# Four stacked graph-attention layers over batched 128-node graphs

A Trainium2 kernel in Tile, and a series of changes to it. Each change is traced through the code, then its result is given.

The kernel runs in three phases over `NB` graphs: phase one builds `hT` and the statistics of pairwise differences, phase two scores pairs and fills `yT`, and phase three runs the layers' attention in groups of `GC` graphs. In phase three each group is a Python generator; a new one starts every `APART` steps, and each step advances every running group by one `next`, older groups first. A group takes 63 calls, numbered here from 0, so call k of group g falls on step `APART` * g + k. TensorE writes the eight `ps` banks of PSUM, VectorE and ScalarE move results into SBUF tags such as `tr2`, `tr4`, `vals`, `xh`, `sel` and `xs`, and the sync queue loads, into `adj` among others, and stores. Data dependencies order the engines, a tile gets its slot at its first write, and tiles of one tag are first written in code order.

## The inputs

The reference program's inputs, by name, type and shape:

~~~text
x: float32 [128, 128, 128]
adj: int32 [128, 128, 128]
L0_gnn_W1: float32 [64, 128]
L0_gnn_b1: float32 [64]
L0_gnn_g1: float32 [64]
L0_gnn_be1: float32 [64]
L0_gnn_W2: float32 [1, 64]
L0_gnn_b2: float32 [1]
L0_gnn_Wg: float32 [128, 128]
L0_gnn_bg: float32 [128]
L0_gnn_gg: float32 [128]
L0_gnn_beg: float32 [128]
L0_gnn_Wt: float32 [128, 256]
L0_gnn_bt: float32 [128]
L1_gnn_W1: float32 [8, 128, 32]
L1_gnn_a1: float32 [8, 64]
L1_gnn_W2: float32 [256, 128]
L1_gnn_a2: float32 [256]
L2_gnn_a1: float32 [128, 1]
L2_gnn_a2: float32 [128, 1]
L3_gnn_a: float32 [128, 128, 8]
L3_gnn_qw: float32 [128, 128]
L3_gnn_qb: float32 [128]
L3_gnn_kw: float32 [128, 128]
L3_gnn_kb: float32 [128]
L3_gnn_vw: float32 [128, 128]
L3_gnn_vb: float32 [128]
L3_gnn_pw: float32 [128, 128]
L3_gnn_pb: float32 [128]
~~~

## The kernel

This version passes the check below.

~~~python
from contextlib import ExitStack
import concourse.bass as bass
import concourse.tile as tile
from concourse import mybir
from concourse.masks import make_identity
from concourse._compat import with_exitstack
F32 = mybir.dt.float32
I32 = mybir.dt.int32
AF = mybir.ActivationFunctionType
ALU = mybir.AluOpType
AX = mybir.AxisListType
PSUM = bass.MemoryType.PSUM
P = 128
EPS = 1e-5
NEG = -9000000000000000.0
BS = 16
HB = BS // 2
NK = P // BS
GB = 4
GC = 2
NH, DH = 8, 32
NT = 8
APART = 16
def bcast(ap, pos, n):
    dims = [list(d) for d in ap.ap]
    return bass.AP(tensor=ap.tensor, offset=ap.offset, ap=dims[:pos] + [[0, n]] + dims[pos:])
@with_exitstack
def kernel_body(ctx: ExitStack, tc: tile.TileContext, x, adj, w, out):
    nc = tc.nc
    NB = x.shape[0]
    x_t = x.rearrange("b n c -> n b c")
    adj_t = adj.rearrange("b n m -> n b m")
    out_t = out.rearrange("b n c -> n b c")
    const = ctx.enter_context(tc.tile_pool(name="const", bufs=1))
    def cst(name, shape, dtype=F32):
        return const.tile(shape, dtype, tag=name, name=name)
    ident = cst("ident", [P, P])
    make_identity(nc, ident)
    nhalf = cst("nhalf", [P, GB])
    nc.vector.memset(nhalf, -0.5)
    ones_row = cst("ones_row", [1, P])
    nc.vector.memset(ones_row, 1.0)
    def column(name, ap, twice=False):
        t = cst(name, [P, 1])
        n = ap.shape[0]
        src = ap.rearrange("(c o) -> c o", o=1)
        nc.sync.dma_start(t[0:n], src)
        if twice:
            nc.sync.dma_start(t[n : 2 * n], src)
        return t
    b1 = column("b1", w["L0_gnn_b1"], True)
    g1 = column("g1", w["L0_gnn_g1"], True)
    be1 = column("be1", w["L0_gnn_be1"], True)
    bg = column("bg", w["L0_gnn_bg"])
    gg = column("gg", w["L0_gnn_gg"])
    beg = column("beg", w["L0_gnn_beg"])
    qb = column("qb", w["L3_gnn_qb"])
    kb = column("kb", w["L3_gnn_kb"])
    w_slide = cst("w_slide", [P, 55])
    nc.vector.memset(w_slide, 0.0)
    w2_col = w["L0_gnn_W2"].rearrange("u o -> o u")
    nc.sync.dma_start(w_slide[0:64, 23:24], w2_col)
    nc.sync.dma_start(w_slide[64:128, 31:32], w2_col)
    w1T = cst("w1T", [P, 64])
    wgT = cst("wgT", [P, P])
    wtT = cst("wtT", [P, 2, P])
    qwT = cst("qwT", [P, P])
    kwT = cst("kwT", [P, P])
    vwT = cst("vwT", [P, P])
    pwT = cst("pwT", [P, P])
    w1c = cst("w1c", [P, NH, DH])
    f1w = cst("f1w", [P, NH])
    f2bc = cst("f2bc", [P, NH, P])
    w2c = cst("w2c", [P, 2, P])
    g1bc = cst("g1bc", [P, 2, P])
    g2bc = cst("g2bc", [P, 2, P])
    a1bc = cst("a1bc", [P, P])
    a2bc = cst("a2bc", [P, P])
    aT = cst("aT", [P, NT, P])
    bt_row = cst("bt_row", [1, P])
    vb_row = cst("vb_row", [1, P])
    pb_row = cst("pb_row", [1, P])
    b2_row = cst("b2_row", [1, P])
    half_upper = cst("half_upper", [P, P])
    q_avg = cst("q_avg", [P, P])
    with tc.tile_pool(name="wload", bufs=2) as wl, tc.tile_pool(
        name="wps", bufs=2, space=PSUM
    ) as wps:
        def transposed(dst, src):
            n = src.shape[0]
            raw = wl.tile([P, P], F32, tag="raw", name="raw")
            nc.sync.dma_start(raw[0:n, :], src)
            pt = wps.tile([P, P], F32, tag="pt", name="pt")
            nc.tensor.transpose(pt[:, 0:n], raw[0:n, :], ident[0:n, 0:n])
            nc.scalar.copy(dst, pt[:, 0:n])
        transposed(w1T, w["L0_gnn_W1"])
        transposed(wgT, w["L0_gnn_Wg"])
        for s in range(2):
            transposed(wtT[:, s, :], w["L0_gnn_Wt"][:, s * P : (s + 1) * P])
        transposed(qwT, w["L3_gnn_qw"])
        transposed(kwT, w["L3_gnn_kw"])
        transposed(vwT, w["L3_gnn_vw"])
        transposed(pwT, w["L3_gnn_pw"])
        nc.sync.dma_start(w1c, w["L1_gnn_W1"].rearrange("h f d -> f h d"))
        a1b = wl.tile([P, NH, 2 * DH], F32, tag="a1b", name="a1b")
        nc.sync.dma_start(a1b, bcast(w["L1_gnn_a1"], 0, P))
        prod = wl.tile([P, NH, DH], F32, tag="prod", name="prod")
        nc.vector.tensor_tensor(prod, w1c, a1b[:, :, 0:DH], ALU.mult)
        nc.vector.tensor_reduce(f1w, prod, AX.X, ALU.add)
        prod = wl.tile([P, NH, DH], F32, tag="prod", name="prod")
        nc.vector.tensor_tensor(prod, w1c, a1b[:, :, DH : 2 * DH], ALU.mult)
        f2w = wl.tile([P, NH], F32, tag="f2w", name="f2w")
        nc.vector.tensor_reduce(f2w, prod, AX.X, ALU.add)
        nc.vector.tensor_copy(f2bc, bcast(f2w, 2, P))
        nc.sync.dma_start(w2c, w["L1_gnn_W2"].rearrange("(s k) c -> k s c", k=P))
        a2b = wl.tile([P, 2, P], F32, tag="a2b", name="a2b")
        nc.sync.dma_start(a2b, bcast(w["L1_gnn_a2"].rearrange("(s c) -> s c", s=2), 0, P))
        for s, dst in ((0, g1bc), (1, g2bc)):
            prod2 = wl.tile([P, 2, P], F32, tag="prod2", name="prod2")
            nc.vector.tensor_tensor(prod2, w2c, bcast(a2b[:, s, :], 1, 2), ALU.mult)
            gw = wl.tile([P, 2], F32, tag="gw", name="gw")
            nc.vector.tensor_reduce(gw, prod2, AX.X, ALU.add)
            nc.vector.tensor_copy(dst, bcast(gw, 2, P))
        for src, dst in ((w["L2_gnn_a1"], a1bc), (w["L2_gnn_a2"], a2bc)):
            acol = wl.tile([P, 1], F32, tag="acol", name="acol")
            nc.sync.dma_start(acol, src)
            nc.vector.tensor_copy(dst, acol.to_broadcast([P, P]))
        araw = wl.tile([P, P, NT], F32, tag="araw", name="araw", bufs=1)
        nc.sync.dma_start(araw, w["L3_gnn_a"])
        nc.vector.tensor_copy(aT, araw.rearrange("d e t -> d t e"))
        for src, dst in (
            (w["L0_gnn_bt"], bt_row),
            (w["L3_gnn_vb"], vb_row),
            (w["L3_gnn_pb"], pb_row),
        ):
            nc.sync.dma_start(dst, src.rearrange("(o c) -> o c", o=1))
        b2s = wl.tile([1, 1], F32, tag="b2s", name="b2s")
        nc.sync.dma_start(b2s, w["L0_gnn_b2"].rearrange("(o c) -> o c", o=1))
        nc.vector.tensor_copy(b2_row, b2s.to_broadcast([1, P]))
        nc.gpsimd.memset(half_upper, 1.0)
        nc.gpsimd.affine_select(
            out=half_upper, in_=half_upper, compare_op=ALU.is_ge, fill=0.0, base=0,
            pattern=[[1, P]], channel_multiplier=-1,
        )
        hid = wl.tile([P, P], F32, tag="raw", name="hid")
        nc.vector.tensor_scalar(hid, ident, 0.5, None, ALU.mult)
        nc.vector.tensor_tensor(half_upper, half_upper, hid, ALU.subtract)
        for s in range(2):
            nc.vector.tensor_tensor(
                q_avg[:, s * 64 : s * 64 + 64], hid[:, 0:64], hid[:, 64:128], ALU.add
            )
    y_pool = ctx.enter_context(tc.tile_pool(name="y_pool", bufs=1))
    yT = y_pool.tile([P, NB, P], F32, tag="yT", name="yT")
    y_mv = y_pool.tile([P, NB // GB, 2], F32, tag="y_mv", name="y_mv")
    y_sc = cst("y_sc", [P, 1])
    y_bi = cst("y_bi", [P, 1])
    def normalised(pool, xt, G):
        s6 = pool.tile([P, G, 6], F32, tag="ln_s6", name="ln_s6")
        mv = pool.tile([P, G, 2], F32, tag="ln_mv", name="ln_mv")
        for g in range(G):
            nc.vector.bn_stats(s6[:, g, :], xt[:, g, :])
            nc.vector.bn_aggr(mv[:, g, :], s6[:, g, :])
        ve = pool.tile([P, G], F32, tag="ln_ve", name="ln_ve")
        nc.vector.tensor_scalar(ve, mv[:, :, 1], EPS, None, ALU.add)
        rs = pool.tile([P, G], F32, tag="ln_rs", name="ln_rs")
        nc.gpsimd.tensor_tensor(rs, ve, nhalf[:, 0:G], ALU.pow)
        xn = pool.tile([P, G, P], F32, tag="ln_xn", name="ln_xn")
        for g in range(G):
            nc.vector.tensor_scalar(
                xn[:, g, :], xt[:, g, :], mv[:, g, 0:1], rs[:, g : g + 1], ALU.subtract, ALU.mult
            )
        return xn
    def mean_var(pool, groups, pairs, pooled=None):
        def total(values, tag):
            acc = pool.tile([P, 1], F32, tag=tag, name=tag)
            for i, (wt, v) in enumerate(values):
                s = pool.tile([P, 1], F32, tag="mv_s", name="mv_s")
                nc.vector.tensor_reduce(s, v, AX.X, ALU.add)
                if i == 0:
                    nc.vector.tensor_scalar(acc, s, wt, None, ALU.mult)
                else:
                    nc.vector.scalar_tensor_tensor(acc, s, wt, acc, ALU.mult, ALU.add)
            if pooled is None:
                return acc
            pq = pooled.tile([P, 1], F32, tag="pt", name="mv_ps")
            nc.tensor.matmul(pq, q_avg, acc, start=True, stop=True)
            res = pool.tile([P, 1], F32, tag=tag + "q", name=tag + "q")
            nc.vector.tensor_copy(res, pq)
            return res
        mean = total([(wt, m) for wt, m, _ in groups], "mv_m")
        spread = []
        for wt, m, v in groups:
            dev = pool.tile([P, pairs], F32, tag="mv_dev", name="mv_dev")
            nc.vector.tensor_scalar(dev, m, mean, None, ALU.subtract)
            nc.vector.tensor_tensor(dev, dev, dev, ALU.mult)
            nc.vector.tensor_tensor(dev, dev, v, ALU.add)
            spread.append((wt, dev))
        return mean, total(spread, "mv_v")
    def affine(pool, sc, bi, mean, var, bias, gain, shift):
        ve = pool.tile([P, 1], F32, tag="af_ve", name="af_ve")
        nc.vector.tensor_scalar(ve, var, EPS, None, ALU.add)
        rs = pool.tile([P, 1], F32, tag="af_rs", name="af_rs")
        nc.gpsimd.tensor_tensor(rs, ve, nhalf[:, 0:1], ALU.pow)
        nc.vector.tensor_tensor(sc, rs, gain, ALU.mult)
        if bias is None:
            off = pool.tile([P, 1], F32, tag="af_off", name="af_off")
            nc.vector.tensor_scalar(off, mean, -1.0, None, ALU.mult)
        else:
            mb = pool.tile([P, 1], F32, tag="af_mb", name="af_mb")
            nc.vector.tensor_tensor(mb, mean, bias, ALU.add)
            off = pool.tile([P, 1], F32, tag="af_off", name="af_off")
            nc.vector.tensor_tensor(off, bias, mb, ALU.subtract)
        nc.vector.scalar_tensor_tensor(bi, off, sc, shift, ALU.mult, ALU.add)
    with tc.tile_pool(name="h_pool", bufs=1) as h_pool:
        hT = h_pool.tile([P, NB, P], F32, tag="hT", name="hT")
        h_sc = h_pool.tile([P, 1], F32, tag="h_sc", name="h_sc")
        h_bi = h_pool.tile([P, 1], F32, tag="h_bi", name="h_bi")
        def pair_block(dpool, ppool, b, k):
            i0, n = BS * k, P - BS * k
            d = dpool.tile([P, BS * P], F32, tag="d", name="d")
            dv = d[:, 0 : BS * n].rearrange("p (i j) -> p i j", i=BS)
            hb = hT[:, b, :]
            nc.vector.tensor_tensor(
                dv, bcast(hb[:, i0:P], 1, BS), bcast(hb[:, i0 : i0 + BS], 2, n), ALU.subtract
            )
            nc.scalar.activation(dv, dv, AF.Abs)
            ni = HB // 2 if n * HB > 512 else HB
            ph = ppool.tile([P, 2, 512], F32, tag="ph", name="ph")
            for s in range(HB // ni):
                for a in range(2):
                    r0 = HB * a + ni * s
                    nc.tensor.matmul(
                        ph[64 * a : 64 * a + 64, s, 0 : ni * n], w1T, dv[:, r0 : r0 + ni, :],
                        start=True, stop=True,
                    )
            return ph, n, ni
        blocks = [(b, k) for b in range(NB) for k in range(NK)]
        with tc.tile_pool(name="a2", bufs=2) as a2, tc.tile_pool(
            name="a_d", bufs=3
        ) as a_d, tc.tile_pool(name="a_ph", bufs=3, space=PSUM) as a_ph, tc.tile_pool(
            name="a_ps", bufs=2, space=PSUM
        ) as a_ps:
            st = a2.tile([P, 4, NB], F32, tag="st", name="st", bufs=1)
            def load_norm(g):
                b0 = g * GB
                xg = a2.tile([P, GB, P], F32, tag="xg", name="xg")
                nc.sync.dma_start(xg, x_t[:, b0 : b0 + GB, :])
                xn = normalised(a2, xg, GB)
                pt = a_ps.tile([P, GB, P], F32, tag="pt", name="pt")
                for i in range(GB):
                    nc.tensor.transpose(pt[:, i, :], xn[:, i, :], ident)
                nc.scalar.activation(hT[:, b0 : b0 + GB, :], pt, AF.Relu)
            stats = {}
            n_once = NK
            n_twice = sum(2 if (P - BS * k) * HB > 512 else 1 for k in range(NK - 1))
            def block_stats(b, k, ph, n, ni):
                if k == 0:
                    stats["once"] = a2.tile([P, n_once, 6], F32, tag="once", name="once")
                    stats["twice"] = a2.tile([P, n_twice, 6], F32, tag="twice", name="twice")
                    stats["n"] = 0
                once, twice = stats["once"], stats["twice"]
                ns = HB // ni
                v = ph[:, 0:ns, 0 : ni * n].rearrange("p s (i j) -> p s i j", j=n)
                for s in range(ns):
                    if n > BS:
                        nc.vector.bn_stats(twice[:, stats["n"], :], v[:, s, :, BS:n])
                        stats["n"] += 1
                nc.vector.bn_stats(
                    once[:, k, :], v[:, :, :, 0:BS] if ns > 1 else v[:, 0, :, 0:BS]
                )
                if k == NK - 1:
                    mv = a2.tile([P, 4], F32, tag="mv", name="mv")
                    nc.vector.bn_aggr(mv[:, 0:2], once.rearrange("p a b -> p (a b)"))
                    nc.vector.bn_aggr(mv[:, 2:4], twice.rearrange("p a b -> p (a b)"))
                    nc.vector.tensor_copy(st[:, :, b], mv)
            load_norm(0)
            ahead = pair_block(a_d, a_ph, *blocks[0])
            for i, (b, k) in enumerate(blocks):
                if k == NK // 2 and b % GB == GB // 2 and b // GB + 1 < NB // GB:
                    load_norm(b // GB + 1)
                now = ahead
                if i + 1 < len(blocks):
                    ahead = pair_block(a_d, a_ph, *blocks[i + 1])
                block_stats(b, k, *now)
            share = BS / P
            mean, var = mean_var(
                a2,
                [
                    (share / NB, st[:, 0, :], st[:, 1, :]),
                    ((1.0 - share) / NB, st[:, 2, :], st[:, 3, :]),
                ],
                NB,
                a_ps,
            )
            affine(a2, h_sc, h_bi, mean, var, b1, g1, be1)
        with tc.tile_pool(name="b2", bufs=2) as b2p, tc.tile_pool(
            name="b_d", bufs=2
        ) as b_d, tc.tile_pool(name="b_ph", bufs=2, space=PSUM) as b_ph, tc.tile_pool(
            name="b_s", bufs=2, space=PSUM
        ) as b_s, tc.tile_pool(name="b_ps", bufs=2, space=PSUM) as b_ps:
            uppers = []
            for i in range(2):
                u = b2p.tile([P, GB, P], F32, tag=f"u{i}", name=f"u{i}", bufs=1)
                nc.gpsimd.memset(u, 0.0)
                uppers.append(u)
            scores = {}
            adjs = {}
            def block_scores(b, k, ph, n, ni):
                ns = HB // ni
                zs = b2p.tile([P, HB * P], F32, tag="zs", name="zs")
                zv = zs[:, 0 : HB * n]
                nc.scalar.activation(
                    zv.rearrange("p (s e) -> p s e", s=ns), ph[:, 0:ns, 0 : ni * n],
                    AF.Identity, bias=h_bi, scale=h_sc,
                )
                nc.vector.scalar_tensor_tensor(zv, zv, 0.01, zv, ALU.mult, ALU.max)
                if k == 0:
                    scores[b] = b_s.tile([P, P], F32, tag="sc", name="sc")
                sc = scores[b]
                q = BS * k // 32 * 32
                for r in range(HB):
                    t = BS * k - q + r
                    nc.tensor.matmul(
                        sc[q : q + 32, BS * k : P], w_slide[:, 23 - t : 55 - t],
                        zv[:, r * n : (r + 1) * n],
                        start=BS * k == q and r == 0,
                        stop=BS * (k + 1) == q + 32 and r == HB - 1,
                    )
                if k == NK - 1:
                    u = uppers[b // GB % 2]
                    for q in range(0, P, 32):
                        nc.vector.tensor_tensor(
                            u[q : q + 32, b % GB, q:P], sc[q : q + 32, q:P],
                            half_upper[q : q + 32, q:P], ALU.mult,
                        )
                    del scores[b]
            def attention(g):
                b0 = g * GB
                u = uppers[g % 2]
                flat = "p g j -> p (g j)"
                pz = b_ps.tile([P, GB, P], F32, tag="pb", name="pz")
                for i in range(GB):
                    nc.tensor.matmul(pz[:, i, :], hT[:, b0 + i, :], wgT, start=True, stop=True)
                zg = b2p.tile([P, GB, P], F32, tag="zg", name="zg")
                nc.scalar.copy(zg, pz)
                yield
                negm = b2p.tile([P, GB, P], F32, tag="negm", name="negm")
                nc.vector.tensor_scalar(negm, adjs.pop(g), 0, NEG, ALU.is_le, ALU.mult)
                yield
                pl = b_ps.tile([P, GB, P], F32, tag="pb", name="pl")
                plf = pl.rearrange(flat)
                nc.tensor.matmul(plf, ident, u.rearrange(flat), start=True, stop=False)
                for i in range(GB):
                    nc.tensor.matmul(pl[:, i, :], u[:, i, :], ident, start=False, stop=False)
                nc.tensor.matmul(pl, ones_row, bcast(b2_row, 1, GB), start=False, stop=False)
                nc.tensor.matmul(plf, ident, negm.rearrange(flat), start=False, stop=True)
                yield
                mx = b2p.tile([P, GB], F32, tag="mx", name="mx")
                nc.vector.tensor_reduce(mx, pl, AX.X, ALU.max)
                e = b2p.tile([P, GB, P], F32, tag="e", name="e")
                nc.vector.tensor_tensor(e, pl, bcast(mx, 2, P), ALU.subtract)
                yield
                nc.scalar.activation(e, e, AF.Exp)
                yield
                sm = b2p.tile([P, GB], F32, tag="sm", name="sm")
                nc.vector.tensor_reduce(sm, e, AX.X, ALU.add)
                ri = b2p.tile([P, GB], F32, tag="ri", name="ri")
                nc.vector.reciprocal(ri, sm)
                nc.vector.tensor_tensor(e, e, bcast(ri, 2, P), ALU.mult)
                yield
                pt = b_ps.tile([P, GB, P], F32, tag="pb", name="pt")
                for i in range(GB):
                    nc.tensor.transpose(pt[:, i, :], e[:, i, :], ident)
                yield
                eT = b2p.tile([P, GB, P], F32, tag="eT", name="eT")
                nc.scalar.copy(eT, pt)
                yield
                py = b_ps.tile([P, GB, P], F32, tag="pb", name="py")
                for i in range(GB):
                    nc.tensor.matmul(py[:, i, :], zg[:, i, :], eT[:, i, :], start=True, stop=True)
                yield
                nc.scalar.activation(yT[:, b0 : b0 + GB, :], py, AF.Identity, bias=bg)
                yield
                y6 = b2p.tile([P, GB, 6], F32, tag="y6", name="y6")
                for i in range(GB):
                    nc.vector.bn_stats(y6[:, i, :], yT[:, b0 + i, :])
                nc.vector.bn_aggr(y_mv[:, g, :], y6.rearrange("p a b -> p (a b)"))
            tail = iter(())
            ahead = pair_block(b_d, b_ph, *blocks[0])
            for i, (b, k) in enumerate(blocks):
                if k == 0 and b % GB == 0:
                    adjs[b // GB] = b2p.tile([P, GB, P], I32, tag="adj", name="adj")
                    nc.sync.dma_start(adjs[b // GB], adj_t[:, b : b + GB, :])
                now = ahead
                if i + 1 < len(blocks):
                    ahead = pair_block(b_d, b_ph, *blocks[i + 1])
                block_scores(b, k, *now)
                next(tail, None)
                if k == NK - 1 and b % GB == GB - 1:
                    tail = attention(b // GB)
            for _ in tail:
                pass
            n_parts = NB // GB
            mean, var = mean_var(
                b2p, [(1.0 / n_parts, y_mv[:, :, 0], y_mv[:, :, 1])], n_parts
            )
            affine(b2p, y_sc, y_bi, mean, var, None, gg, beg)
        with tc.tile_pool(name="c2", bufs=2) as c2, tc.tile_pool(name="c3", bufs=3) as c3, tc.tile_pool(
            name="c6", bufs=6
        ) as c6, tc.tile_pool(name="c_ps", bufs=8, space=PSUM) as c_ps:
            flat = "p g j -> p (g j)"
            def psum(name, m=GC):
                return c_ps.tile([P, m, P], F32, tag="ps", name=name)
            def short(m, name, dtype=F32):
                return c2.tile(
                    [P, m, P], dtype, tag=f"tr{m}", name=name, bufs=8 if m == GC else 5
                )
            def transposed_relu(xn):
                pt = psum("pt")
                for g in range(GC):
                    nc.tensor.transpose(pt[:, g, :], xn[:, g, :], ident)
                t = c2.tile([P, GC, P], F32, tag="hT", name="hTc", bufs=3)
                nc.scalar.activation(t, pt, AF.Relu)
                return t
            def exponentials(l, m):
                mx = c3.tile([P, m], F32, tag=f"mx{m}", name="mx")
                nc.vector.tensor_reduce(mx, l, AX.X, ALU.max)
                nc.vector.tensor_tensor(l, l, bcast(mx, 2, P), ALU.subtract)
                nc.scalar.activation(l, l, AF.Exp)
            def leaky(z, m, slope):
                zc = short(m, "zc")
                nc.scalar.copy(zc, z)
                l = short(m, "l")
                nc.vector.scalar_tensor_tensor(
                    l.rearrange(flat), z.rearrange(flat), slope, zc.rearrange(flat),
                    ALU.mult, ALU.max,
                )
                return l
            def transposes(e, m):
                pt = psum("pt", m)
                for g in range(m):
                    nc.tensor.transpose(pt[:, g, :], e[:, g, :], ident)
                eT = short(m, "eT")
                nc.scalar.copy(eT, pt)
                return eT
            def reciprocal_sums(e):
                sm = c3.tile([P, GC], F32, tag="sm", name="sm")
                nc.vector.tensor_reduce(sm, e, AX.X, ALU.add)
                ri = c3.tile([P, GC], F32, tag="ri", name="ri")
                nc.vector.reciprocal(ri, sm)
                return ri
            def elu(xh, ex):
                nc.scalar.activation(ex, xh, AF.Exp)
                nc.vector.tensor_scalar(ex, ex, 1.0, -1.0, ALU.min, ALU.add)
                nc.vector.scalar_tensor_tensor(ex, xh, 0.0, ex, ALU.max, ALU.add)
            def state(name):
                return c6.tile([P, GC, P], F32, tag="xs", name=name)
            loaded = {}
            def load(g):
                b0 = g * GC
                xg = c2.tile([P, GC, P], F32, tag="xg", name="xg")
                nc.sync.dma_start(xg, x_t[:, b0 : b0 + GC, :])
                ad = c2.tile([P, GC, P], I32, tag="adj", name="adj", bufs=4)
                nc.sync.dma_start(ad, adj_t[:, b0 : b0 + GC, :])
                loaded[g] = xg, ad
            def single_head(z, values, after):
                l = leaky(z, GC, 0.2)
                yield
                exponentials(l, GC)
                yield
                ri = reciprocal_sums(l)
                eT = transposes(l, GC)
                yield
                po = psum("po")
                for g in range(GC):
                    nc.tensor.matmul(po[:, g, :], eT[:, g, :], values[:, g, :], start=True, stop=True)
                yield
                xh = short(GC, "xh1")
                nc.vector.tensor_tensor(xh, po, bcast(ri, 2, P), ALU.mult)
                ex = short(GC, "ex1")
                elu(xh.rearrange(flat), ex.rearrange(flat))
                xo = state("xo")
                nc.vector.tensor_tensor(xo, ex, after, ALU.add)
                return xo
            def group(g):
                b0 = g * GC
                xg, ad = loaded.pop(g)
                if g + 1 < NB // GC:
                    load(g + 1)
                negm = c2.tile([P, GC, P], F32, tag="negm", name="negm")
                nc.vector.tensor_scalar(negm, ad, 0, NEG, ALU.is_le, ALU.mult)
                yl = short(GC, "yl")
                nc.scalar.activation(yl, yT[:, b0 : b0 + GC, :], AF.Identity, bias=y_bi, scale=y_sc)
                nc.vector.scalar_tensor_tensor(yl, yl, 0.01, yl, ALU.mult, ALU.max)
                yield
                po = psum("po")
                nc.tensor.matmul(po, ones_row, bcast(bt_row, 1, GC), start=True, stop=False)
                for i in range(GC):
                    nc.tensor.matmul(po[:, i, :], hT[:, b0 + i, :], wtT[:, 0, :], start=False, stop=False)
                    nc.tensor.matmul(
                        po[:, i, :], yl[:, i, :], wtT[:, 1, :], start=False, stop=i == GC - 1
                    )
                yield
                x1 = state("x1")
                nc.vector.tensor_tensor(x1, po, xg, ALU.add)
                xn = normalised(c2, x1, GC)
                yield
                h1T = transposed_relu(xn)
                x1h = state("x1h")
                nc.vector.scalar_tensor_tensor(
                    x1h.rearrange(flat), xn.rearrange(flat), 0.0, x1.rearrange(flat),
                    ALU.max, ALU.add,
                )
                yield
                vals = c2.tile([P, GC, NH, DH + 1], F32, tag="vals", name="vals", bufs=2)
                nc.gpsimd.memset(vals[:, :, :, DH : DH + 1], 1.0)
                pv = c_ps.tile([P, GC, NH, DH], F32, tag="ps", name="pv")
                for i in range(GC):
                    nc.tensor.matmul(pv[:, i], h1T[:, i, :], w1c, start=True, stop=True)
                nc.vector.tensor_copy(
                    vals.rearrange("p g h d -> p (g h) d")[:, :, 0:DH],
                    pv.rearrange("p g h d -> p (g h) d"),
                )
                xh = c2.tile([P, GC, NH, DH], F32, tag="xh", name="xh", bufs=2)
                yield
                for i in range(GC):
                    pa = c_ps.tile([P, NH, DH + 1], F32, tag="ps", name="pa")
                    for h0 in range(0, NH, 4):
                        z = psum("z", 4)
                        nc.tensor.matmul(
                            z, h1T[:, i, :], bcast(f1w[:, h0 : h0 + 4], 2, P), start=True, stop=False
                        )
                        nc.tensor.matmul(z, ident, bcast(negm[:, i, :], 1, 4), start=False, stop=False)
                        for h in range(4):
                            nc.tensor.matmul(
                                z[:, h, :], f2bc[:, h0 + h, :], h1T[:, i, :], start=False, stop=h == 3
                            )
                        yield
                        l = leaky(z, 4, 0.2)
                        yield
                        exponentials(l, 4)
                        yield
                        eT = transposes(l, 4)
                        yield
                        for h in range(4):
                            nc.tensor.matmul(
                                pa[:, h0 + h, :], eT[:, h, :], vals[:, i, h0 + h, :], start=True, stop=True
                            )
                    ri = c3.tile([P, NH], F32, tag="ri8", name="ri8")
                    nc.vector.reciprocal(ri, pa[:, :, DH])
                    nc.vector.tensor_tensor(xh[:, i], pa[:, :, 0:DH], bcast(ri, 2, DH), ALU.mult)
                    yield
                xc = c2.tile([P, GC, 2, P], F32, tag="xc", name="xc", bufs=1)
                elu(xh.rearrange("p g h d -> p (g h d)"), xc.rearrange("p g s k -> p (g s k)"))
                yield
                pt = c_ps.tile([P, 2, GC, P], F32, tag="ps", name="ptx")
                for s in range(2):
                    for i in range(GC):
                        nc.tensor.transpose(pt[:, s, i, :], xc[:, i, s, :], ident)
                xcT = c2.tile([P, 2, GC, P], F32, tag="xcT", name="xcT", bufs=1)
                nc.scalar.copy(xcT, pt)
                yield
                ph2 = psum("ph2")
                for i in range(GC):
                    for s in range(2):
                        nc.tensor.matmul(
                            ph2[:, i, :], xcT[:, s, i, :], w2c[:, s, :], start=s == 0, stop=s == 1
                        )
                h2 = c2.tile([P, GC, P], F32, tag="v", name="h2", bufs=3)
                nc.vector.tensor_copy(h2, ph2)
                z = psum("z2")
                nc.tensor.matmul(z, ident, negm, start=True, stop=False)
                for s in range(2):
                    nc.tensor.matmul(z, g2bc[:, s, :], xcT[:, s], start=False, stop=False)
                for i in range(GC):
                    for s in range(2):
                        nc.tensor.matmul(
                            z[:, i, :], xcT[:, s, i, :], g1bc[:, s, :],
                            start=False, stop=i == GC - 1 and s == 1,
                        )
                yield
                x2 = yield from single_head(z, h2, x1h)
                xn = normalised(c2, x2, GC)
                yield
                h2T = transposed_relu(xn)
                hv = c2.tile([P, GC, P], F32, tag="v", name="hv", bufs=3)
                nc.vector.tensor_scalar(hv, xn, 0.0, None, ALU.max)
                yield
                z = psum("z3")
                nc.tensor.matmul(z, ident, negm, start=True, stop=False)
                nc.tensor.matmul(z, a2bc, h2T, start=False, stop=False)
                for i in range(GC):
                    nc.tensor.matmul(z[:, i, :], h2T[:, i, :], a1bc, start=False, stop=i == GC - 1)
                yield
                x3 = yield from single_head(z, hv, x2)
                xn = normalised(c2, x3, GC)
                yield
                h3T = transposed_relu(xn)
                yield
                sides = []
                for wT, bias, name in ((qwT, qb, "srcT"), (kwT, kb, "dstT")):
                    pp = psum("pp")
                    nc.tensor.matmul(pp, wT, h3T, start=True, stop=True)
                    side = c2.tile([P, GC, P], F32, tag=name, name=name, bufs=1)
                    nc.scalar.activation(side, pp, AF.Identity, bias=bias)
                    sides.append(side)
                srcT, dstT = sides
                pv = psum("pv3")
                nc.tensor.matmul(pv, ones_row, bcast(vb_row, 1, GC), start=True, stop=False)
                for i in range(GC):
                    nc.tensor.matmul(pv[:, i, :], h3T[:, i, :], vwT, start=False, stop=i == GC - 1)
                val = c2.tile([P, GC, P], F32, tag="v", name="val", bufs=3)
                nc.vector.tensor_copy(val, pv)
                yield
                sel = c2.tile([P, GC, P], F32, tag="sel", name="sel", bufs=2)
                for t in range(NT):
                    pp = psum("pp")
                    nc.tensor.matmul(pp, aT[:, t, :], srcT, start=True, stop=True)
                    tt = short(GC, "tt")
                    nc.scalar.copy(tt, pp)
                    if t > 0:
                        is_t = short(GC, "is_t", I32)
                        nc.vector.tensor_scalar(is_t, ad, t, None, ALU.is_equal)
                    yield
                    ps = psum("ps")
                    for i in range(GC):
                        nc.tensor.matmul(ps[:, i, :], tt[:, i, :], dstT[:, i, :], start=True, stop=True)
                    yield
                    if t == 0:
                        nc.vector.tensor_copy(sel, ps)
                    else:
                        nc.vector.copy_predicated(sel, is_t, ps)
                none = short(GC, "none")
                nc.vector.tensor_scalar(none, ad, -1, -3.0e38, ALU.is_equal, ALU.mult)
                nc.vector.scalar_tensor_tensor(sel, sel, 0.2, sel, ALU.mult, ALU.max)
                nc.vector.tensor_tensor(sel, none, sel, ALU.add)
                yield
                exponentials(sel, GC)
                yield
                ri = reciprocal_sums(sel)
                nc.vector.tensor_tensor(sel, sel, bcast(ri, 2, P), ALU.mult)
                yield
                eT = transposes(sel, GC)
                yield
                pv = psum("pv4")
                for i in range(GC):
                    nc.tensor.matmul(pv[:, i, :], val[:, i, :], eT[:, i, :], start=True, stop=True)
                avT = short(GC, "avT")
                nc.scalar.copy(avT, pv)
                yield
                po = psum("po4")
                nc.tensor.matmul(po, ones_row, bcast(pb_row, 1, GC), start=True, stop=False)
                for i in range(GC):
                    nc.tensor.matmul(po[:, i, :], avT[:, i, :], pwT, start=False, stop=i == GC - 1)
                yield
                x4 = state("x4")
                nc.vector.tensor_tensor(x4, po, x3, ALU.add)
                nc.sync.dma_start(out_t[:, b0 : b0 + GC, :], x4)
            load(0)
            running = []
            g = step = 0
            while running or g < NB // GC:
                if g < NB // GC and step % APART == 0:
                    running.append(group(g))
                    g += 1
                running = [gen for gen in running if next(gen, False) is None]
                step += 1
_WEIGHTS = [
    "L0_gnn_W1", "L0_gnn_b1", "L0_gnn_g1", "L0_gnn_be1", "L0_gnn_W2", "L0_gnn_b2", "L0_gnn_Wg",
    "L0_gnn_bg", "L0_gnn_gg", "L0_gnn_beg", "L0_gnn_Wt", "L0_gnn_bt",
    "L1_gnn_W1", "L1_gnn_a1", "L1_gnn_W2", "L1_gnn_a2",
    "L2_gnn_a1", "L2_gnn_a2",
    "L3_gnn_a", "L3_gnn_qw", "L3_gnn_qb", "L3_gnn_kw", "L3_gnn_kb", "L3_gnn_vw", "L3_gnn_vb",
    "L3_gnn_pw", "L3_gnn_pb",
]
def program(arrays):
    import concourse.bacc as bacc
    nc = bacc.Bacc("TRN2", target_bir_lowering=False, num_devices=1)
    ins, aps = {}, {}
    for name in ["x", "adj"] + _WEIGHTS:
        a = arrays[name]
        ins[f"in_{name}"] = a
        aps[name] = nc.dram_tensor(
            f"in_{name}", a.shape, mybir.dt.from_np(a.dtype), kind="ExternalInput"
        ).ap()
    out = nc.dram_tensor("out_0", arrays["x"].shape, F32, kind="ExternalOutput").ap()
    with tile.TileContext(nc) as tc:
        kernel_body(tc, aps["x"], aps["adj"], aps, out)
    return nc, ins
def kernel(**inputs):
    import numpy as np
    from concourse.bass_utils import run_bass_kernel_spmd
    arrays = {n: np.ascontiguousarray(inputs[n]) for n in ["x", "adj"] + _WEIGHTS}
    nc, ins = program(arrays)
    r = run_bass_kernel_spmd(nc, [ins], core_ids=[0])
    return r.results[0]["out_0"]
~~~

## The check

Each version is built for the chip and then run in the instruction-level simulator with its race detector on. The run must end, and the outputs must be finite and agree with the reference within bounds. A version can fail by a data race (a PSUM bank conflict among them), a semaphore race, a deadlock, NaN or inf, wrong values, a read of memory that it has not written, or a refusal by the build. The simulator fills memory that was never written with NaN and refuses most reads of bytes that still belong to an earlier tile. Tile gives a tile its slot at its first write; tiles of one tag take their slots in the order in which the code first writes them, while other ready work may be reordered; a deadlock over slots is found when the kernel is built.

## Change 1, to the kernel above

~~~diff
--- before.py
+++ after.py
@@ -460,7 +460,7 @@
                 b0 = g * GC
                 xg = c2.tile([P, GC, P], F32, tag="xg", name="xg")
                 nc.sync.dma_start(xg, x_t[:, b0 : b0 + GC, :])
-                ad = c2.tile([P, GC, P], I32, tag="adj", name="adj", bufs=4)
+                ad = c2.tile([P, GC, P], I32, tag="adj", name="adj", bufs=3)
                 nc.sync.dma_start(ad, adj_t[:, b0 : b0 + GC, :])
                 loaded[g] = xg, ad
             def single_head(z, values, after):
@@ -521,7 +521,7 @@
                     vals.rearrange("p g h d -> p (g h) d")[:, :, 0:DH],
                     pv.rearrange("p g h d -> p (g h) d"),
                 )
-                xh = c2.tile([P, GC, NH, DH], F32, tag="xh", name="xh", bufs=2)
+                xh = c2.tile([P, GC, NH, DH], F32, tag="xh", name="xh", bufs=1)
                 yield
                 for i in range(GC):
                     pa = c_ps.tile([P, NH, DH + 1], F32, tag="ps", name="pa")
~~~

The change cuts the `adj` tag from four buffers to three and the `xh` tag from two to one. Two things are to be checked: whether the read of `ad` by `none` can be reached while the load three groups later waits for that slot, and whether `elu` has read `xh` before the next group's first write to it must proceed.

Call k of group g falls on step 16g + k. `load(g + 3)` runs in call 0 of group g + 2, step 16g + 32. Groups g to g + 2 hold the three `adj` slots, and group g's `ad` is read last by `none` in call 56. By then group g + 3 has made calls 0 to 7. Its `negm`, the `ident` matmul into `z`, and `zc` and `l` on `tr4` wait for the load; its only `tr2` tile, `yl`, does not. Its waiting `z` keeps one of eight `ps` banks.

Group g + 2's last `tr4` tile, the `eT` of call 21, comes at step 16g + 53, ahead of that `zc` at 16g + 54. Its `tr2` tiles resume in call 26, step 16g + 58, behind `none`. Nothing ahead of `none` on `tr2` needs the load, so `none` runs and frees the slot.

`xh` is first written in call 13 and read last by `elu` in call 23. The next group's first write falls on step 16g + 29, after `elu` at 16g + 23, so the single slot passes on in code order.

Verdict: it passes the check.

Result: the version passed the check.

## Change 2, to the kernel above

~~~diff
--- before.py
+++ after.py
@@ -512,7 +512,7 @@
                     ALU.max, ALU.add,
                 )
                 yield
-                vals = c2.tile([P, GC, NH, DH + 1], F32, tag="vals", name="vals", bufs=2)
+                vals = c2.tile([P, GC, NH, DH + 1], F32, tag="vals", name="vals", bufs=1)
                 nc.gpsimd.memset(vals[:, :, :, DH : DH + 1], 1.0)
                 pv = c_ps.tile([P, GC, NH, DH], F32, tag="ps", name="pv")
                 for i in range(GC):
@@ -521,7 +521,7 @@
                     vals.rearrange("p g h d -> p (g h) d")[:, :, 0:DH],
                     pv.rearrange("p g h d -> p (g h) d"),
                 )
-                xh = c2.tile([P, GC, NH, DH], F32, tag="xh", name="xh", bufs=2)
+                xh = c2.tile([P, GC, NH, DH], F32, tag="xh", name="xh", bufs=1)
                 yield
                 for i in range(GC):
                     pa = c_ps.tile([P, NH, DH + 1], F32, tag="ps", name="pa")
~~~

The change gives the `vals` and `xh` tags one buffer each instead of two. Two things are to be checked: whether a group's last `pa` matmuls can finish while the next group's `memset` of `vals` waits for the slot, and whether the last read of `xh` in `elu` depends on nothing that waits for the next group's `xh`.

Call k of group g falls on step 16g + k. The `memset` of `vals` is in call 4 and the last `pa` matmuls are in call 22. The next group's `memset` therefore falls on step 16g + 20, two steps ahead of the matmuls at 16g + 22 that free the one slot, and it waits for them.

Those matmuls read their own group's `vals` and the `eT` of call 21, step 16g + 21. The next group's first `tr4` tile, `zc` of call 6, falls on step 16g + 22, behind that `eT`. On `ps`, the next group's `pv` stands ahead of the `pt` that feeds `eT`, but its first write is a matmul of `h1T` and `w1c`, which needs no `vals`; it keeps one of eight banks. `pa` has had its bank since call 18. The matmuls finish and the slot is freed.

`xh` is first written in call 13, and `elu` reads it last in call 23 after `pa` is scaled in call 22. The next group's first write falls on step 16g + 29, after `elu` at 16g + 23, so `elu` has no such wait ahead of it.

Verdict: it passes the check.

Result: the version passed the check.

## Change 3, to the kernel above

This one passes the check and is taken as given; some later changes start from it.

~~~diff
--- before.py
+++ after.py
@@ -422,10 +422,11 @@
                 t = c2.tile([P, GC, P], F32, tag="hT", name="hTc", bufs=3)
                 nc.scalar.activation(t, pt, AF.Relu)
                 return t
-            def exponentials(l, m):
+            def exponentials(l, m, src=None):
+                src = l if src is None else src
                 mx = c3.tile([P, m], F32, tag=f"mx{m}", name="mx")
-                nc.vector.tensor_reduce(mx, l, AX.X, ALU.max)
-                nc.vector.tensor_tensor(l, l, bcast(mx, 2, P), ALU.subtract)
+                nc.vector.tensor_reduce(mx, src, AX.X, ALU.max)
+                nc.vector.tensor_tensor(l, src, bcast(mx, 2, P), ALU.subtract)
                 nc.scalar.activation(l, l, AF.Exp)
             def leaky(z, m, slope):
                 zc = short(m, "zc")
~~~

## Change 4, to the kernel above

~~~diff
--- before.py
+++ after.py
@@ -20,7 +20,7 @@
 GC = 2
 NH, DH = 8, 32
 NT = 8
-APART = 16
+APART = 14
 def bcast(ap, pos, n):
     dims = [list(d) for d in ap.ap]
     return bass.AP(tensor=ap.tensor, offset=ap.offset, ap=dims[:pos] + [[0, n]] + dims[pos:])
@@ -154,7 +154,7 @@
     y_mv = y_pool.tile([P, NB // GB, 2], F32, tag="y_mv", name="y_mv")
     y_sc = cst("y_sc", [P, 1])
     y_bi = cst("y_bi", [P, 1])
-    def normalised(pool, xt, G):
+    def normalised(pool, xt, G, rs_tag):
         s6 = pool.tile([P, G, 6], F32, tag="ln_s6", name="ln_s6")
         mv = pool.tile([P, G, 2], F32, tag="ln_mv", name="ln_mv")
         for g in range(G):
@@ -245,7 +245,7 @@
                 b0 = g * GB
                 xg = a2.tile([P, GB, P], F32, tag="xg", name="xg")
                 nc.sync.dma_start(xg, x_t[:, b0 : b0 + GB, :])
-                xn = normalised(a2, xg, GB)
+                xn = normalised(a2, xg, GB, "rs")
                 pt = a_ps.tile([P, GB, P], F32, tag="pt", name="pt")
                 for i in range(GB):
                     nc.tensor.transpose(pt[:, i, :], xn[:, i, :], ident)
@@ -413,7 +413,7 @@
                 return c_ps.tile([P, m, P], F32, tag="ps", name=name)
             def short(m, name, dtype=F32):
                 return c2.tile(
-                    [P, m, P], dtype, tag=f"tr{m}", name=name, bufs=8 if m == GC else 5
+                    [P, m, P], dtype, tag=f"tr{m}", name=name, bufs=10 if m == GC else 5
                 )
             def transposed_relu(xn):
                 pt = psum("pt")
@@ -460,7 +460,7 @@
                 b0 = g * GC
                 xg = c2.tile([P, GC, P], F32, tag="xg", name="xg")
                 nc.sync.dma_start(xg, x_t[:, b0 : b0 + GC, :])
-                ad = c2.tile([P, GC, P], I32, tag="adj", name="adj", bufs=4)
+                ad = c2.tile([P, GC, P], I32, tag="adj", name="adj", bufs=3)
                 nc.sync.dma_start(ad, adj_t[:, b0 : b0 + GC, :])
                 loaded[g] = xg, ad
             def single_head(z, values, after):
@@ -503,7 +503,7 @@
                 yield
                 x1 = state("x1")
                 nc.vector.tensor_tensor(x1, po, xg, ALU.add)
-                xn = normalised(c2, x1, GC)
+                xn = normalised(c2, x1, GC, "rs")
                 yield
                 h1T = transposed_relu(xn)
                 x1h = state("x1h")
@@ -580,7 +580,7 @@
                         )
                 yield
                 x2 = yield from single_head(z, h2, x1h)
-                xn = normalised(c2, x2, GC)
+                xn = normalised(c2, x2, GC, "rs")
                 yield
                 h2T = transposed_relu(xn)
                 hv = c2.tile([P, GC, P], F32, tag="v", name="hv", bufs=3)
@@ -593,7 +593,7 @@
                     nc.tensor.matmul(z[:, i, :], h2T[:, i, :], a1bc, start=False, stop=i == GC - 1)
                 yield
                 x3 = yield from single_head(z, hv, x2)
-                xn = normalised(c2, x3, GC)
+                xn = normalised(c2, x3, GC, "rs")
                 yield
                 h3T = transposed_relu(xn)
                 yield
~~~

The change starts groups 14 steps apart instead of 16, cuts `adj` to three buffers, raises `tr2` to ten, and adds an `rs_tag` argument to `normalised`. Two things are to be checked: whether `none` can release its `ad` without waiting, through `tr2` and `tr4` order, on the group needing that slot, and whether six `xs` slots serve the groups now in flight.

Call k of group g now falls on step 14g + k. `load(3)` runs in call 0 of group 2, step 28, while groups 0, 1 and 2 hold all three `adj` slots. Group 0's `ad` is read last by `none`, step 56; groups 1 and 2 reach theirs at steps 70 and 84. Group 3's `negm` (step 42) reads that load, its `z` takes `negm` through `ident` (step 47), and its `zc` is a `tr4` tile at step 48.

Group 2's last `eT`, call 21, is a `tr4` tile at step 49, so it must follow that `zc`. Group 2's `pa` (50), `xc`, `xcT` and `z2` (53) need this `eT`, and its `zc` from `z2` is a `tr2` tile at step 54. `none` is a `tr2` tile at step 56 and must follow it, however many slots are free. So `load(3)` waits for `none`, `none` for group 2's `zc`, that for `eT`, `eT` for group 3's `zc`, and that for `load(3)`, with zero of three slots free.

Up to step 56 at most five `xs` states live, as `x3` of group 0, `x2` and `x3` of group 1 and two `x1h` at step 51; six slots serve. The circle on `adj` remains.

Verdict: it deadlocks.

Result: the version deadlocked.

~~~text
DeadlockException: Deadlock detected!
Tile adj_32485 (needed by I-32486, InstDMACopy from kernel.py::464) is waiting for a slot of tag 'adj' (without tag= or offset=, a tile's tag is its name) of pool 'c2' (bufs=3); all of that tag's slots are held by adj_32174, adj_32178, adj_32286.
Tile vals_33309 (needed by I-33310, InstMemset from kernel.py::516) is waiting for a slot of tag 'vals' (without tag= or offset=, a tile's tag is its name) of pool 'c2' (bufs=2); all of that tag's slots are held by vals_32582, vals_32912.
Tile xg_33575 (needed by I-33576, InstDMACopy from kernel.py::462) is waiting for a slot of tag 'xg' (without tag= or offset=, a tile's tag is its name) of pool 'c2' (bufs=2); all of that tag's slots are held by xg_32793, xg_33171.
[cut]
~~~

## Change 5, on top of change 1

~~~diff
--- before.py
+++ after.py
@@ -20,7 +20,7 @@
 GC = 2
 NH, DH = 8, 32
 NT = 8
-APART = 16
+APART = 12
 def bcast(ap, pos, n):
     dims = [list(d) for d in ap.ap]
     return bass.AP(tensor=ap.tensor, offset=ap.offset, ap=dims[:pos] + [[0, n]] + dims[pos:])
~~~

The change starts a new group every 12 steps instead of every 16, with every buffer count left as it is. Two things are to be checked: whether the six `xs` slots cover the states alive in the groups now overlapping, and whether `none` can read its `ad` without waiting, through `tr2` and `tr4` order, on the group whose load needs that `adj` slot.

Call k of group g now falls on step 12g + k. States are written in calls 2, 3, 30, 37 and 62. At step 51 the live ones are `x3` of groups 0 and 1, `x1h` of groups 2, 3 and 4, and `x1` of group 4: six. Group 4's `x1` ends there, before group 2 writes `x2` at step 54, so the six `xs` slots cover the states up to step 56.

`load(3)` runs in call 0 of group 2, step 24. Groups 0, 1 and 2 hold all three `adj` slots, and the first last read is group 0's `none`, step 56. Group 3's `negm` (step 36) needs the load, its `z` (41) needs `negm`, and its `zc` is a `tr4` tile at step 42.

Group 2 writes `tr4` tiles after that: `zc` and `l` at step 43 and `eT` at 45. They must follow group 3's `zc`. Group 2's `pa` (46), `xcT` (48) and `z2` (49) depend on them, and its `zc` from `z2` is a `tr2` tile at step 50, ahead of `none` at 56. So `none` waits for group 2, group 2 for group 3's `zc`, that for `load(3)`, and `load(3)` for `none`: zero of three slots ever frees.

Verdict: it deadlocks.

Result: the version deadlocked.

~~~text
DeadlockException: Deadlock detected!
Tile adj_32438 (needed by I-32439, InstDMACopy from kernel.py::464) is waiting for a slot of tag 'adj' (without tag= or offset=, a tile's tag is its name) of pool 'c2' (bufs=3); all of that tag's slots are held by adj_32174, adj_32178, adj_32271.
Tile vals_33188 (needed by I-33189, InstMemset from kernel.py::516) is waiting for a slot of tag 'vals' (without tag= or offset=, a tile's tag is its name) of pool 'c2' (bufs=2); all of that tag's slots are held by vals_32528, vals_32828.
Tile xg_33428 (needed by I-33429, InstDMACopy from kernel.py::462) is waiting for a slot of tag 'xg' (without tag= or offset=, a tile's tag is its name) of pool 'c2' (bufs=2); all of that tag's slots are held by xg_32691, xg_33031.
[cut]
~~~

## Change 6, on top of change 3

~~~diff
--- before.py
+++ after.py
@@ -20,7 +20,7 @@
 GC = 2
 NH, DH = 8, 32
 NT = 8
-APART = 16
+APART = 14
 def bcast(ap, pos, n):
     dims = [list(d) for d in ap.ap]
     return bass.AP(tensor=ap.tensor, offset=ap.offset, ap=dims[:pos] + [[0, n]] + dims[pos:])
@@ -154,7 +154,7 @@
     y_mv = y_pool.tile([P, NB // GB, 2], F32, tag="y_mv", name="y_mv")
     y_sc = cst("y_sc", [P, 1])
     y_bi = cst("y_bi", [P, 1])
-    def normalised(pool, xt, G):
+    def normalised(pool, xt, G, rs_tag):
         s6 = pool.tile([P, G, 6], F32, tag="ln_s6", name="ln_s6")
         mv = pool.tile([P, G, 2], F32, tag="ln_mv", name="ln_mv")
         for g in range(G):
@@ -245,7 +245,7 @@
                 b0 = g * GB
                 xg = a2.tile([P, GB, P], F32, tag="xg", name="xg")
                 nc.sync.dma_start(xg, x_t[:, b0 : b0 + GB, :])
-                xn = normalised(a2, xg, GB)
+                xn = normalised(a2, xg, GB, "rs")
                 pt = a_ps.tile([P, GB, P], F32, tag="pt", name="pt")
                 for i in range(GB):
                     nc.tensor.transpose(pt[:, i, :], xn[:, i, :], ident)
@@ -413,7 +413,7 @@
                 return c_ps.tile([P, m, P], F32, tag="ps", name=name)
             def short(m, name, dtype=F32):
                 return c2.tile(
-                    [P, m, P], dtype, tag=f"tr{m}", name=name, bufs=8 if m == GC else 5
+                    [P, m, P], dtype, tag=f"tr{m}", name=name, bufs=10 if m == GC else 5
                 )
             def transposed_relu(xn):
                 pt = psum("pt")
@@ -461,7 +461,7 @@
                 b0 = g * GC
                 xg = c2.tile([P, GC, P], F32, tag="xg", name="xg")
                 nc.sync.dma_start(xg, x_t[:, b0 : b0 + GC, :])
-                ad = c2.tile([P, GC, P], I32, tag="adj", name="adj", bufs=4)
+                ad = c2.tile([P, GC, P], I32, tag="adj", name="adj", bufs=3)
                 nc.sync.dma_start(ad, adj_t[:, b0 : b0 + GC, :])
                 loaded[g] = xg, ad
             def single_head(z, values, after):
@@ -504,7 +504,7 @@
                 yield
                 x1 = state("x1")
                 nc.vector.tensor_tensor(x1, po, xg, ALU.add)
-                xn = normalised(c2, x1, GC)
+                xn = normalised(c2, x1, GC, "rs")
                 yield
                 h1T = transposed_relu(xn)
                 x1h = state("x1h")
@@ -581,7 +581,7 @@
                         )
                 yield
                 x2 = yield from single_head(z, h2, x1h)
-                xn = normalised(c2, x2, GC)
+                xn = normalised(c2, x2, GC, "rs")
                 yield
                 h2T = transposed_relu(xn)
                 hv = c2.tile([P, GC, P], F32, tag="v", name="hv", bufs=3)
@@ -594,7 +594,7 @@
                     nc.tensor.matmul(z[:, i, :], h2T[:, i, :], a1bc, start=False, stop=i == GC - 1)
                 yield
                 x3 = yield from single_head(z, hv, x2)
-                xn = normalised(c2, x3, GC)
+                xn = normalised(c2, x3, GC, "rs")
                 yield
                 h3T = transposed_relu(xn)
                 yield
~~~

The change sets `APART` to 14, gives `adj` three buffers and `tr2` ten, and passes a new `rs_tag` argument to `normalised`. Two things are to be checked: whether every call of `normalised` matches its new signature, and whether the last read of `ad` in `none` is reachable when a later group's `negm`, and the `tr4` and `tr2` tiles ordered behind it, wait for that slot.

`normalised` now takes four parameters. It is called as `normalised(a2, xg, GB, "rs")` and, in `group`, with `x1`, `x2` and `x3` followed by `GC, "rs"`. All four calls match, and the body never reads `rs_tag`, so this place holds.

Call k of group g falls on step 14g + k. Group 0's `ad` is read last by `none` in call 56, a `tr2` tile. Ahead of it on `tr2`, at step 54, stands the `zc` that group 2 copies from `z2` in call 26. `z2` reads `xcT`, which comes through `xc` and `xh` from the `pa` matmuls of step 50, and those read the `eT` of call 21, a `tr4` tile at step 49.

Ahead of that `eT` on `tr4` is group 3's `zc` at step 48. It reads `z`, which adds `negm`, which reads the `ad` of `load(3)`, coded at step 28. Groups 0, 1 and 2 hold all three `adj` slots; groups 1 and 2 reach `none` only at steps 70 and 84. The load waits for `none`, `none` for group 2's `zc`, that for `eT`, and `eT` for group 3's `zc`, which waits for the load. Ten `tr2` slots do not alter this order, and no step can proceed.

Verdict: it deadlocks.

Result: the version deadlocked.

~~~text
DeadlockException: Deadlock detected!
Tile adj_32485 (needed by I-32486, InstDMACopy from kernel.py::465) is waiting for a slot of tag 'adj' (without tag= or offset=, a tile's tag is its name) of pool 'c2' (bufs=3); all of that tag's slots are held by adj_32174, adj_32178, adj_32286.
Tile vals_33309 (needed by I-33310, InstMemset from kernel.py::517) is waiting for a slot of tag 'vals' (without tag= or offset=, a tile's tag is its name) of pool 'c2' (bufs=2); all of that tag's slots are held by vals_32582, vals_32912.
Tile xg_33575 (needed by I-33576, InstDMACopy from kernel.py::463) is waiting for a slot of tag 'xg' (without tag= or offset=, a tile's tag is its name) of pool 'c2' (bufs=2); all of that tag's slots are held by xg_32793, xg_33171.
[cut]
~~~

## Change 7, on top of change 3

~~~diff
--- before.py
+++ after.py
@@ -154,7 +154,7 @@
     y_mv = y_pool.tile([P, NB // GB, 2], F32, tag="y_mv", name="y_mv")
     y_sc = cst("y_sc", [P, 1])
     y_bi = cst("y_bi", [P, 1])
-    def normalised(pool, xt, G):
+    def normalised(pool, xt, G, rs_tag):
         s6 = pool.tile([P, G, 6], F32, tag="ln_s6", name="ln_s6")
         mv = pool.tile([P, G, 2], F32, tag="ln_mv", name="ln_mv")
         for g in range(G):
@@ -245,7 +245,7 @@
                 b0 = g * GB
                 xg = a2.tile([P, GB, P], F32, tag="xg", name="xg")
                 nc.sync.dma_start(xg, x_t[:, b0 : b0 + GB, :])
-                xn = normalised(a2, xg, GB)
+                xn = normalised(a2, xg, GB, "rs")
                 pt = a_ps.tile([P, GB, P], F32, tag="pt", name="pt")
                 for i in range(GB):
                     nc.tensor.transpose(pt[:, i, :], xn[:, i, :], ident)
@@ -413,7 +413,7 @@
                 return c_ps.tile([P, m, P], F32, tag="ps", name=name)
             def short(m, name, dtype=F32):
                 return c2.tile(
-                    [P, m, P], dtype, tag=f"tr{m}", name=name, bufs=8 if m == GC else 5
+                    [P, m, P], dtype, tag=f"tr{m}", name=name, bufs=10 if m == GC else 6
                 )
             def transposed_relu(xn):
                 pt = psum("pt")
@@ -461,7 +461,7 @@
                 b0 = g * GC
                 xg = c2.tile([P, GC, P], F32, tag="xg", name="xg")
                 nc.sync.dma_start(xg, x_t[:, b0 : b0 + GC, :])
-                ad = c2.tile([P, GC, P], I32, tag="adj", name="adj", bufs=4)
+                ad = c2.tile([P, GC, P], I32, tag="adj", name="adj", bufs=3)
                 nc.sync.dma_start(ad, adj_t[:, b0 : b0 + GC, :])
                 loaded[g] = xg, ad
             def single_head(z, values, after):
@@ -504,7 +504,7 @@
                 yield
                 x1 = state("x1")
                 nc.vector.tensor_tensor(x1, po, xg, ALU.add)
-                xn = normalised(c2, x1, GC)
+                xn = normalised(c2, x1, GC, "rs")
                 yield
                 h1T = transposed_relu(xn)
                 x1h = state("x1h")
@@ -513,7 +513,7 @@
                     ALU.max, ALU.add,
                 )
                 yield
-                vals = c2.tile([P, GC, NH, DH + 1], F32, tag="vals", name="vals", bufs=2)
+                vals = c2.tile([P, GC, NH, DH + 1], F32, tag="vals", name="vals", bufs=1)
                 nc.gpsimd.memset(vals[:, :, :, DH : DH + 1], 1.0)
                 pv = c_ps.tile([P, GC, NH, DH], F32, tag="ps", name="pv")
                 for i in range(GC):
@@ -522,7 +522,7 @@
                     vals.rearrange("p g h d -> p (g h) d")[:, :, 0:DH],
                     pv.rearrange("p g h d -> p (g h) d"),
                 )
-                xh = c2.tile([P, GC, NH, DH], F32, tag="xh", name="xh", bufs=2)
+                xh = c2.tile([P, GC, NH, DH], F32, tag="xh", name="xh", bufs=1)
                 yield
                 for i in range(GC):
                     pa = c_ps.tile([P, NH, DH + 1], F32, tag="ps", name="pa")
@@ -581,7 +581,7 @@
                         )
                 yield
                 x2 = yield from single_head(z, h2, x1h)
-                xn = normalised(c2, x2, GC)
+                xn = normalised(c2, x2, GC, "rs")
                 yield
                 h2T = transposed_relu(xn)
                 hv = c2.tile([P, GC, P], F32, tag="v", name="hv", bufs=3)
@@ -594,7 +594,7 @@
                     nc.tensor.matmul(z[:, i, :], h2T[:, i, :], a1bc, start=False, stop=i == GC - 1)
                 yield
                 x3 = yield from single_head(z, hv, x2)
-                xn = normalised(c2, x3, GC)
+                xn = normalised(c2, x3, GC, "rs")
                 yield
                 h3T = transposed_relu(xn)
                 yield
@@ -613,7 +613,7 @@
                 val = c2.tile([P, GC, P], F32, tag="v", name="val", bufs=3)
                 nc.vector.tensor_copy(val, pv)
                 yield
-                sel = c2.tile([P, GC, P], F32, tag="sel", name="sel", bufs=2)
+                sel = c2.tile([P, GC, P], F32, tag="sel", name="sel", bufs=1)
                 for t in range(NT):
                     pp = psum("pp")
                     nc.tensor.matmul(pp, aT[:, t, :], srcT, start=True, stop=True)
~~~

The change cuts `adj` to three buffers and `vals`, `xh` and `sel` to one, raises `tr2` to ten and `tr4` to six, and adds an `rs_tag` argument. Two things are to be checked: whether the transposes of `sel` can finish while the next group's first copy into `sel` waits, and whether `none` can release `ad` without needing the group that waits for its slot.

Call k of group g falls on step 16g + k. `sel` is first written by the copy in call 42 and read last by the transposes in call 59. The next group's copy, step 16g + 58, waits for the transposes at 16g + 59. These need `sel` scaled in call 58 and a `ps` bank. The only `ps` tile coded between is the next group's `pp`, made from `aT` and `srcT`; the waiting copy keeps one of eight banks. The transposes finish.

`load(g + 3)` waits for `none` at step 16g + 56. Group g + 3 has by then coded `negm`, `z`, and `zc` and `l` on `tr4` behind the load, but on `tr2` only `yl`, which needs no load. Group g + 2's last `eT`, step 16g + 53, precedes that `zc` at 16g + 54, and its `tr2` tiles resume at 16g + 58. `none` runs and frees `ad`.

The `memset` of `vals` at 16g + 52 waits for `pa` at 16g + 54, which reads that `eT` and its own group's `vals`; the waiting `pv` keeps one bank. `xh` passes on from 16g + 23 to 16g + 29. In bytes per partition, `tr2` and `tr4` add 4096 and the cuts remove 6208, so `c2` shrinks.

Verdict: it passes the check.

Result: the version passed the check.
